# A change to a kernel

A Trainium2 kernel in Tile. Each change is traced through the code before it is run; then its result is given, and at the end why.

## The reference

~~~python
import numpy as np
import jax
import jax.numpy as jnp
def _softmax(x, axis=-1):
    return jax.nn.softmax(x, axis=axis)
def _gelu(x):
    return jax.nn.gelu(x, approximate=True)
def _silu(x):
    return jax.nn.silu(x)
def _sigmoid(x):
    return jax.nn.sigmoid(x)
def _layernorm(x, axis=-1, eps=1e-5):
    m = jnp.mean(x, axis=axis, keepdims=True)
    v = jnp.var(x, axis=axis, keepdims=True)
    return (x - m) / jnp.sqrt(v + eps)
def _scatter_add(tgt, idx, src, axis=0):
    return tgt.at[idx].add(src)
def _segment_sum(src, seg, n):
    return jax.ops.segment_sum(src, seg, n)
kernel_name = 'mk_conv_seq_d2_conv_nchw512_ecafca'
def setup_inputs(seed: int = 0):
    np.random.seed(seed)
    _w = jnp.asarray
    def _rec_inputs():
        import jax
        import jax.numpy as jnp
        _gk = jax.random.key(seed)
        x = 7.22e-05 + 1 * jax.random.normal(jax.random.fold_in(_gk, 1), (4, 512, 64, 64), jnp.float32)
        return x
    x = _rec_inputs()
    def _L0_conv_setup():
        import jax, jax.numpy as jnp
        import numpy as np
        B, C, H, W = (4, 512, 64, 64)
        CI = C // 4
        key = jax.random.key(seed)
        ks = jax.random.split(key, 9)
        s = 1.0 / np.sqrt(C)
        si = 1.0 / np.sqrt(CI)
        return {'x': jax.random.normal(ks[0], (B, C, H, W), dtype=jnp.float32), 'wq': jax.random.uniform(ks[1], (CI, C), jnp.float32, -s, s), 'bq': jax.random.uniform(ks[2], (CI,), jnp.float32, -s, s), 'wk': jax.random.uniform(ks[3], (CI, C), jnp.float32, -s, s), 'bk': jax.random.uniform(ks[4], (CI,), jnp.float32, -s, s), 'wv': jax.random.uniform(ks[5], (CI, C), jnp.float32, -s, s), 'bv': jax.random.uniform(ks[6], (CI,), jnp.float32, -s, s), 'wo': jax.random.uniform(ks[7], (C, CI), jnp.float32, -si, si), 'bo': jax.random.uniform(ks[8], (C,), jnp.float32, -si, si)}
    _L0_conv_all = _L0_conv_setup()
    _L0_conv_in = {k: v for k, v in _L0_conv_all.items() if k in ('wq', 'bq', 'wk', 'bk', 'wv', 'bv', 'wo', 'bo', )}
    del _L0_conv_all
    def _L1_conv_setup():
        import jax, jax.numpy as jnp
        import numpy as np
        K = 7
        PAD = 3
        GROUP_CH = 16
        def conv1x1(x, W):
            return jnp.einsum('bchw,oc->bohw', x, W)
        def affine(x, s, b):
            return x * s[None, :, None, None] + b[None, :, None, None]
        def involution(x, Wr, sr, br, Ws, bs):
            B, C, H, W = x.shape
            G = C // GROUP_CH
            w = jax.nn.relu(affine(conv1x1(x, Wr), sr, br))
            w = conv1x1(w, Ws) + bs[None, :, None, None]
            w = w.reshape(B, G, K * K, H, W)
            xp = jnp.pad(x, ((0, 0), (0, 0), (PAD, PAD), (PAD, PAD)))
            patches = jnp.stack([xp[:, :, i:i + H, j:j + W] for i in range(K) for j in range(K)], axis=2)
            patches = patches.reshape(B, G, GROUP_CH, K * K, H, W)
            out = jnp.einsum('bgkhw,bgckhw->bgchw', w, patches)
            return out.reshape(B, C, H, W)
        key = jax.random.key(seed)
        ks = jax.random.split(key, 5)
        B, Cin, H, W = (16, 512, 28, 28)
        Cmid = 128
        Cred = Cmid // 4
        G = Cmid // GROUP_CH
        f32 = jnp.float32
        inp = {'x': jax.random.normal(ks[0], (B, Cin, H, W), f32), 'W1': jax.random.normal(ks[1], (Cmid, Cin), f32) * 0.05, 's1': jnp.ones((Cmid,), f32), 'b1': jnp.zeros((Cmid,), f32), 'Wr': jax.random.normal(ks[2], (Cred, Cmid), f32) * 0.1, 'sr': jnp.ones((Cred,), f32), 'br': jnp.zeros((Cred,), f32), 'Ws': jax.random.normal(ks[3], (K * K * G, Cred), f32) * 0.1, 'bs': jnp.zeros((K * K * G,), f32), 'W3': jax.random.normal(ks[4], (Cin, Cmid), f32) * 0.05, 's3': jnp.ones((Cin,), f32), 'b3': jnp.zeros((Cin,), f32)}
        return inp
    _L1_conv_all = _L1_conv_setup()
    _L1_conv_in = {k: v for k, v in _L1_conv_all.items() if k in ('W1', 's1', 'b1', 'Wr', 'sr', 'br', 'Ws', 'bs', 'W3', 's3', 'b3', )}
    del _L1_conv_all
    return {
        "x": x,
        "L0_conv_wq": _L0_conv_in["wq"],
        "L0_conv_bq": _L0_conv_in["bq"],
        "L0_conv_wk": _L0_conv_in["wk"],
        "L0_conv_bk": _L0_conv_in["bk"],
        "L0_conv_wv": _L0_conv_in["wv"],
        "L0_conv_bv": _L0_conv_in["bv"],
        "L0_conv_wo": _L0_conv_in["wo"],
        "L0_conv_bo": _L0_conv_in["bo"],
        "L1_conv_W1": _L1_conv_in["W1"],
        "L1_conv_s1": _L1_conv_in["s1"],
        "L1_conv_b1": _L1_conv_in["b1"],
        "L1_conv_Wr": _L1_conv_in["Wr"],
        "L1_conv_sr": _L1_conv_in["sr"],
        "L1_conv_br": _L1_conv_in["br"],
        "L1_conv_Ws": _L1_conv_in["Ws"],
        "L1_conv_bs": _L1_conv_in["bs"],
        "L1_conv_W3": _L1_conv_in["W3"],
        "L1_conv_s3": _L1_conv_in["s3"],
        "L1_conv_b3": _L1_conv_in["b3"],
    }
def reference(x, L0_conv_wq, L0_conv_bq, L0_conv_wk, L0_conv_bk, L0_conv_wv, L0_conv_bv, L0_conv_wo, L0_conv_bo, L1_conv_W1, L1_conv_s1, L1_conv_b1, L1_conv_Wr, L1_conv_sr, L1_conv_br, L1_conv_Ws, L1_conv_bs, L1_conv_W3, L1_conv_s3, L1_conv_b3):
    import jax
    import jax.numpy as jnp
    def _L0_conv_ref(x, wq, bq, wk, bk, wv, bv, wo, bo):
        import jax, jax.numpy as jnp
        import numpy as np
        B, C, H, W = (4, 512, 64, 64)
        CI = C // 4
        b, c, h, w = x.shape
        n = h * w
        xf = x.reshape(b, c, n)
        q = jnp.einsum('oc,bcn->bon', wq, xf) + bq[:, None]
        k = jnp.einsum('oc,bcn->bon', wk, xf) + bk[:, None]
        v = jnp.einsum('oc,bcn->bon', wv, xf) + bv[:, None]
        energy = jnp.einsum('bci,bcj->bij', q, k)
        attn = jax.nn.softmax(energy, axis=-1)
        out = jnp.einsum('bcj,bij->bci', v, attn)
        out = jnp.einsum('oc,bcn->bon', wo, out) + bo[:, None]
        out = out.reshape(b, c, h, w) + x
        return out
    def _L1_conv_ref(x, W1, s1, b1, Wr, sr, br, Ws, bs, W3, s3, b3):
        import jax, jax.numpy as jnp
        import numpy as np
        K = 7
        PAD = 3
        GROUP_CH = 16
        def conv1x1(x, W):
            return jnp.einsum('bchw,oc->bohw', x, W)
        def affine(x, s, b):
            return x * s[None, :, None, None] + b[None, :, None, None]
        def involution(x, Wr, sr, br, Ws, bs):
            B, C, H, W = x.shape
            G = C // GROUP_CH
            w = jax.nn.relu(affine(conv1x1(x, Wr), sr, br))
            w = conv1x1(w, Ws) + bs[None, :, None, None]
            w = w.reshape(B, G, K * K, H, W)
            xp = jnp.pad(x, ((0, 0), (0, 0), (PAD, PAD), (PAD, PAD)))
            patches = jnp.stack([xp[:, :, i:i + H, j:j + W] for i in range(K) for j in range(K)], axis=2)
            patches = patches.reshape(B, G, GROUP_CH, K * K, H, W)
            out = jnp.einsum('bgkhw,bgckhw->bgchw', w, patches)
            return out.reshape(B, C, H, W)
        out = jax.nn.relu(affine(conv1x1(x, W1), s1, b1))
        out = involution(out, Wr, sr, br, Ws, bs)
        out = affine(conv1x1(out, W3), s3, b3)
        return out + x
    def _gn(v, G=32, eps=1e-5):
        B_, C_, H_, W_ = v.shape
        g = v.reshape(B_, G, C_ // G, H_, W_)
        m = jnp.mean(g, axis=(2, 3, 4), keepdims=True)
        s = jnp.var(g, axis=(2, 3, 4), keepdims=True)
        return ((g - m) / jnp.sqrt(s + eps)).reshape(v.shape)
    def _ln_c(v, eps=1e-6):
        m = jnp.mean(v, axis=1, keepdims=True)
        s = jnp.var(v, axis=1, keepdims=True)
        return (v - m) / jnp.sqrt(s + eps)
    def _ln_t(v, eps=1e-5):
        m = jnp.mean(v, axis=-1, keepdims=True)
        s = jnp.var(v, axis=-1, keepdims=True)
        return (v - m) / jnp.sqrt(s + eps)
    def _to_tokens(v):
        B_, C_, H_, W_ = v.shape
        return v.reshape(B_, C_, H_ * W_).transpose(0, 2, 1)
    def _from_tokens(t, like):
        B_, C_, H_, W_ = like.shape
        return t.transpose(0, 2, 1).reshape(B_, C_, H_, W_)
    x = _L0_conv_ref(x, L0_conv_wq, L0_conv_bq, L0_conv_wk, L0_conv_bk, L0_conv_wv, L0_conv_bv, L0_conv_wo, L0_conv_bo)
    x = _L1_conv_ref(x, L1_conv_W1, L1_conv_s1, L1_conv_b1, L1_conv_Wr, L1_conv_sr, L1_conv_br, L1_conv_Ws, L1_conv_bs, L1_conv_W3, L1_conv_s3, L1_conv_b3)
    return x
~~~

## The kernel

This version passes the check below.

~~~python
from contextlib import ExitStack
import concourse.bass as bass
import concourse.tile as tile
from concourse import mybir
from concourse._compat import with_exitstack
from concourse.masks import make_identity
F32 = mybir.dt.float32
AF = mybir.ActivationFunctionType
ALU = mybir.AluOpType
AX = mybir.AxisListType
B, C, H, W = 4, 512, 64, 64
N = H * W
P = 128
CT = C // P
CH = 512
NCH = N // CH
RW = CH // W
HF = 256
NHF = N // HF
QU = 1024
K = 7
PAD = 3
NTAP = K * K
GC = 16
G = P // GC
CR = 32
NSLOT = (NTAP + 3) // 4
O_WK, O_WV, O_WQ, O_WO, O_W1, O_W3 = (i * 512 for i in range(6))
O_WP = 6 * 512
O_WT = O_WP + P
O_WR = O_WT + NTAP * G
O_WS = O_WR + P
NWT = O_WS + NSLOT * P
V_BQ, V_BK, V_S1, V_B1, V_SR, V_BR = range(6)
V_BO, V_S3, V_B3 = 6, 10, 14
V_BS = 18
V_BV = V_BS + NTAP
V_BVC = V_BV + P
V_SP, V_BP = V_BVC + 1, V_BVC + 2
NVEC = V_BVC + 3
UR = 4
NT = UR // 2
SR = UR + K - 2
WP = W + 2 * PAD
DXA = 4
TAPS_A_US = 0.70
PE_COLUMN = 0.43 / 256
DVE_OP, POOL_OP = 0.7, 1.28
COPY_US, X_US, PIX_US, LAND_US = (5.9, 4.4), 3.8, 1.5, 3.0
SAFE = (1e-30, 1e20)
@with_exitstack
def fast_path(
    ctx: ExitStack,
    tc: tile.TileContext,
    x: bass.AP,
    wts: bass.AP,
    vecs: bass.AP,
    out: bass.AP,
    verdict,
):
    nc = tc.nc
    def pool(name, bufs, **kw):
        return ctx.enter_context(tc.tile_pool(name=name, bufs=bufs, **kw))
    const = pool("const", 1)
    xpool = pool("x", 6)
    kvpool = pool("kv", 1)
    ptpool = pool("pt", 5)
    sapool = pool("sa", 2)
    sbpool = pool("sb", 1)
    redpool = pool("red", 3)
    work1 = pool("work1", 1)
    work2 = pool("work2", 2)
    prods = pool("prods", 7)
    scratch = pool("scratch", 1, space=bass.MemoryType.DRAM)
    ps = pool("ps", 2, space=bass.MemoryType.PSUM)
    ps1 = pool("ps1", 1, space=bass.MemoryType.PSUM)
    wt = const.tile([P, O_WR], F32, name="wt")
    vec = const.tile([P, NVEC], F32, name="vec")
    ones = const.tile([P, P], F32, name="ones")
    ident = const.tile([P, P], F32, name="ident")
    rls = const.tile([B * NCH, CH], F32, name="rls")
    zero = const.tile([WP, PAD, P], F32, name="zero")
    pix = [
        scratch.tile([H + 2 * PAD, WP, P], F32, tag=f"pix{i}", name=f"pix{i}") for i in range(2)
    ]
    x_r = x.rearrange("b (t p) n -> b p t n", p=P)
    out_r = out.rearrange("b (t p) n -> b p t n", p=P)
    finishing, closing, taps = [], [], []
    pe = 0.0
    due, seen = 0.0, 0.0
    free = {"dve": 0.0, "pool": 0.0, "dma": 0.0}
    tail = []
    reds, sums_c = {}, {}
    pending, loaded = [], {}
    spare = [2, 1]
    def until(us):
        while pe < us and not tail:
            yield "wait"
    def pe_us(us):
        nonlocal pe
        pe += us
    def takes(engine, us):
        free[engine] = max(free[engine], pe) + us
        return free[engine]
    def load_x(kind, b, c):
        xt = xpool.tile([P, CT, CH], F32, tag="x", name=f"{kind}_{b}_{c}")
        takes("dma", X_US)
        nc.sync.dma_start(xt, x_r[b, :, :, c * CH : (c + 1) * CH])
        return xt
    nc.sync.dma_start(wt[:, :O_WQ], wts[:, :O_WQ])
    nc.scalar.dma_start(vec, vecs)
    xa = {(0, c): load_x("xa", 0, c) for c in range(2)}
    xb = {}
    nc.scalar.dma_start(wt[:, O_WQ:], wts[:, O_WQ:O_WR])
    nc.gpsimd.memset(ones, 1.0)
    make_identity(nc, ident)
    nc.gpsimd.memset(zero, 0.0)
    def w_slice(off, t):
        return wt[:, off + t * P : off + (t + 1) * P]
    def v1(i):
        return vec[:, i : i + 1]
    def mm(o, lhsT, rhs, start=True, stop=True, shared=1):
        pe_us(rhs.free_size() * PE_COLUMN / shared)
        nc.tensor.matmul(o, lhsT=lhsT, rhs=rhs, start=start, stop=stop)
    def step(queue, n):
        while n and queue:
            try:
                if next(queue[0]) == "wait":
                    return False
                n -= 1
            except StopIteration:
                queue.pop(0)
        return not n
    def pace():
        nonlocal due, seen
        due, seen = min(due + TAPS_A_US * (pe - seen), 10), pe
        for _ in range(2):
            if due < 1 or not step(taps, 1):
                break
            due -= 1
    def pump():
        for task in list(pending):
            b, u, part, written = task
            if not spare[part]:
                continue
            pending.remove(task)
            spare[part] -= 1
            dx, n = ((0, DXA), (DXA, K - DXA))[part]
            copies = (sapool, sbpool)[part].tile(
                [P, SR, n, P], F32, tag="s", name=f"copies_{b}_{u}_{part}"
            )
            for h in range(2):
                rows = pix[b % 2][UR * u + h : UR * u + h + SR, dx : dx + W, :]
                windows = bass.AP(
                    tensor=rows.tensor, offset=rows.offset, ap=[[P, W], [WP * P, SR], [1, n * P]]
                )
                nc.sync.dma_start(
                    copies[h * W : (h + 1) * W].rearrange("p r x c -> p r (x c)"), windows
                )
            free["dma"] = max(free["dma"], written)
            loaded[b, u, part] = copies, takes("dma", COPY_US[part]) + LAND_US
    def chores():
        step(finishing, 1)
        step(closing, 1)
        pace()
    def involution(b, u):
        i, red = u % 2, reds[b, u // 2]
        yield from until(free["dve"] + 0.5)
        pw = ps1.tile([P, NT, CH], F32, tag="w", name=f"pw_{b}_{u}")
        for t in range(NT):
            rows = slice(t * (P // NT), t * (P // NT) + CR + 1)
            pixels = slice((i * NT + t) * P, (i * NT + t + 1) * P)
            mm(
                pw[:, t, : NTAP * G], red[rows, pixels], wt[rows, O_WT : O_WT + NTAP * G],
                shared=2,
            )
        yield from until(pe + 0.5)
        acc = work2.tile([P, NT, 2, P], F32, tag="acc", name=f"acc_{b}_{u}")
        last_row = K * (K - 1) * G
        first = True
        for part, dxs in enumerate((range(DXA), range(DXA, K))):
            copies, landed = loaded.pop((b, u, part))
            ops = [(dx, dy, 2, (dx * (K - 1) + dy) * G) for dx in dxs for dy in range(0, K - 1, 2)]
            ops += [(dx, K - 1, min(2, dxs.stop - dx), last_row + dx * G) for dx in dxs[::2]]
            for dx, dy, n, col in ops:
                while not tail and (
                    pe < landed or free["dve"] > pe + 3.0 or free["pool"] > pe + 6.0
                ):
                    yield "wait"
                free["pool"] = max(free["pool"], takes("dve", DVE_OP))
                takes("pool", POOL_OP)
                prod = acc
                if not first:
                    prod = prods.tile([P, NT, 2, P], F32, tag="prod", name=f"prod_{b}_{u}_{col}")
                x0 = dx - dxs.start
                if dy < K - 1:
                    image = copies[:, dy : dy + UR, x0, :].rearrange("p (t d) c -> p t d c", t=NT)
                else:
                    image = copies[:, dy : dy + UR - 1 : 2, x0 : x0 + n, :]
                weights = pw[:, :, col : col + n * G].unsqueeze(3)
                nc.vector.tensor_tensor(
                    prod[:, :, :n, :].rearrange("p t d (g c) -> p t d g c", g=G),
                    image.rearrange("p t d (g c) -> p t d g c", g=G),
                    weights.broadcast_to([P, NT, n * G, GC])
                    .rearrange("p t (d g) c -> p t d g c", d=n),
                    ALU.mult,
                )
                if not first:
                    nc.gpsimd.tensor_tensor(
                        acc[:, :, :n, :], acc[:, :, :n, :], prod[:, :, :n, :], ALU.add
                    )
                first = False
                yield
            spare[part] += 1
            pump()
        nc.gpsimd.tensor_tensor(acc[:, :, 0, :], acc[:, :, 0, :], acc[:, :, 1, :], ALU.add)
        closing.append(turn_unit(b, u, acc, takes("pool", POOL_OP / 2)))
    def turn_unit(b, u, acc, done):
        c, i = divmod(u, 2)
        yield from until(done + 2.0)
        if i == 0:
            sums_c[b, c] = work1.tile([P, CH], F32, tag="accT", name=f"accT_{b}_{c}")
        pa = ps.tile([P, NT, P], F32, tag="mm", name=f"pa_{b}_{u}")
        for t in range(NT):
            nc.tensor.transpose(pa[:, t, :], acc[:, t, 0, :], ident)
        pe_us(0.25)
        n = NT * P
        nc.scalar.copy(sums_c[b, c][:, i * n : (i + 1) * n], pa.rearrange("p t c -> p (t c)"))
        yield
        if i:
            closing.append(close_chunk(b, c, sums_c.pop((b, c))))
    def close_chunk(b, c, acc):
        xt = xb[b, c]
        yield
        for t in range(CT):
            py = ps.tile([P, CH], F32, tag="mm", name=f"py_{b}_{c}_{t}")
            mm(py, w_slice(O_W3, t), acc)
            takes("dve", DVE_OP)
            nc.vector.scalar_tensor_tensor(
                xt[:, t, :], py, v1(V_S3 + t), xt[:, t, :], ALU.mult, ALU.add
            )
            for _ in range(2):
                yield
        takes("dma", X_US)
        nc.sync.dma_start(out_r[b, :, :, c * CH : (c + 1) * CH], xt)
        del xb[b, c]
    def keys_values(b):
        kt = kvpool.tile([P, N], F32, tag="k", name=f"k_{b}")
        vT = kvpool.tile([P, N // P, P], F32, tag="v", name=f"v_{b}")
        def turn(c, vs):
            pvt = ps1.tile([P, 4, P], F32, tag="acc", name=f"pvt_{b}_{c}")
            for j in range(4):
                nc.tensor.transpose(pvt[:, j, :], vs[:, j * P : (j + 1) * P], ident)
            pe_us(0.5)
            nc.scalar.copy(vT[:, 4 * c : 4 * c + 4, :], pvt)
        last = None
        for c in range(NCH):
            if c + 1 < NCH and (b, c + 1) not in xa:
                xa[b, c + 1] = load_x("xa", b, c + 1)
            if c == NCH - 3:
                xb[b, 0] = load_x("xb", b, 0)
            if b < 2 and c == 4:
                for rows in (slice(0, PAD), slice(PAD + H, None)):
                    nc.sync.dma_start(pix[b][rows].rearrange("r w c -> w r c"), zero)
                for cols in (slice(0, PAD), slice(PAD + W, None)):
                    nc.sync.dma_start(pix[b][PAD : PAD + H, cols, :], zero[:H])
            xt = xa.pop((b, c))
            pk = ps.tile([P, CH], F32, tag="s", name=f"pk_{b}_{c}")
            for t in range(CT):
                mm(pk, w_slice(O_WK, t), xt[:, t, :], t == 0, t == CT - 1)
                if t % 2:
                    chores()
            nc.scalar.activation(
                kt[:, c * CH : (c + 1) * CH], pk, AF.Identity, bias=v1(V_BK)
            )
            if last is not None:
                turn(c - 1, last)
            pv = ps1.tile([P, CH], F32, tag="po", name=f"pv_{b}_{c}")
            for t in range(CT):
                mm(pv, w_slice(O_WV, t), xt[:, t, :], t == 0, t == CT - 1)
                if t % 2:
                    chores()
            last = work2.tile([P, CH], F32, tag="q", name=f"vs_{b}_{c}")
            nc.scalar.copy(last, pv)
        turn(NCH - 1, last)
        return kt, vT
    def queries(b, c):
        xt = xb[b, c]
        pq = ps.tile([P, CH], F32, tag="mm", name=f"pq_{b}_{c}")
        for t in range(CT):
            mm(pq, w_slice(O_WQ, t), xt[:, t, :], t == 0, t == CT - 1)
        q = work2.tile([P, CH], F32, tag="q", name=f"q_{b}_{c}")
        nc.scalar.activation(q, pq, AF.Identity, bias=v1(V_BQ))
        return q
    def finish_chunk(b, c, po, sums):
        xt = xb[b, c]
        on = work2.tile([P, CH], F32, tag="on", name=f"on_{b}_{c}")
        nc.scalar.copy(on, po)
        for _ in range(3):
            yield
        pl = ps.tile([P, CH], F32, tag="mm", name=f"pl_{b}_{c}")
        mm(pl, ones, sums)
        rl = work1.tile([P, CH], F32, tag="rl", name=f"rl_{b}_{c}")
        for i in range(4):
            yield
            cols = slice(i * P, (i + 1) * P)
            takes("dve", 0.9)
            nc.vector.reciprocal(rl[:, cols], pl[:, cols])
        nc.sync.dma_start(rls[b * NCH + c : b * NCH + c + 1, :], rl[:1, :])
        takes("dve", DVE_OP)
        nc.vector.tensor_tensor(on, on, rl, ALU.mult)
        for _ in range(5):
            yield
        for t in range(CT):
            pw = ps.tile([P, CH], F32, tag="mm", name=f"pwo_{b}_{c}_{t}")
            mm(pw, w_slice(O_WO, t), on)
            takes("dve", DVE_OP)
            nc.vector.scalar_tensor_tensor(
                xt[:, t, :], pw, bo[:, t : t + 1], xt[:, t, :], ALU.add, ALU.add
            )
            yield
            if t != 1:
                yield
        p1 = ps.tile([P, CH], F32, tag="mm", name=f"p1_{b}_{c}")
        for t in range(CT):
            mm(p1, w_slice(O_W1, t), xt[:, t, :], t == 0, t == CT - 1)
            if t == 1:
                yield
        o1 = work1.tile([P, CH], F32, tag="o1", name=f"o1_{b}_{c}")
        nc.scalar.activation(o1, p1, AF.Relu, bias=v1(V_B1), scale=v1(V_S1))
        for t in range(CT):
            nc.scalar.activation(xt[:, t, :], xt[:, t, :], AF.Identity, bias=v1(V_B3 + t))
            if t % 2:
                yield
        pp = ps.tile([P, CH // P, P], F32, tag="mm", name=f"pp_{b}_{c}")
        for t in range(CH // P):
            nc.tensor.transpose(pp[:, t, :], o1[:, t * P : (t + 1) * P], ident)
        pe_us(0.5)
        o1t = work1.tile([P, CH // P, P], F32, tag="o1t", name=f"o1t_{b}_{c}")
        nc.scalar.copy(o1t, pp)
        for h in range(2):
            row = PAD + c * RW + h
            nc.sync.dma_start(
                pix[b % 2][row : row + RW - 1 : 2, PAD : PAD + W, :].rearrange("r w c -> w r c"),
                o1t[h * W : (h + 1) * W],
            )
        written = takes("dma", PIX_US) + LAND_US
        pr = ps.tile([P, CH], F32, tag="mm", name=f"pr_{b}_{c}")
        mm(pr, w_slice(O_WP, 0), o1)
        red = redpool.tile([P, CH], F32, tag="red", name=f"red_{b}_{c}")
        nc.scalar.activation(red, pr, AF.Relu, bias=v1(V_BP), scale=v1(V_SP))
        yield
        reds[b, c] = red
        for u in range(max(2 * c - 1, 0), 2 * c + 1 + (c == NCH - 1)):
            pending.extend((b, u, part, written) for part in range(2))
            taps.append(involution(b, u))
        pump()
    def attention(b, kt, vT):
        nj = N // P
        qs, pts, pos, paccs = {}, {}, {}, {}
        qs[0] = queries(b, 0)
        def score(n):
            c, j = divmod(n, nj)
            pss = ps.tile([P, CH], F32, tag="s", name=f"pss_{b}_{c}_{j}")
            mm(pss, kt[:, j * P : (j + 1) * P], qs[c])
            pt = ptpool.tile([P, CH], F32, tag="pt", name=f"pt_{b}_{c}_{j}")
            nc.scalar.activation(pt, pss, AF.Exp)
            pts[n] = pt
        score(0)
        score(1)
        for n in range(NCH * nj):
            c, j = divmod(n, nj)
            if j == 0:
                pos[c] = ps1.tile([P, CH], F32, tag="po", name=f"po_{b}_{c}")
                paccs[c] = ps1.tile([P, CH], F32, tag="acc", name=f"pacc_{b}_{c}")
            if j == 14 and c + 1 < NCH:
                xb[b, c + 1] = load_x("xb", b, c + 1)
            if j == 8 and c == NCH - 1 and b + 1 < B:
                for i in range(2):
                    xa[b + 1, i] = load_x("xa", b + 1, i)
            if j == nj - 8 and c + 1 < NCH:
                qs[c + 1] = queries(b, c + 1)
            if n + 2 < NCH * nj:
                score(n + 2)
            pt = pts.pop(n)
            mm(pos[c], vT[:, j, :], pt, j == 0, j == nj - 1)
            takes("dve", DVE_OP)
            if j == 0:
                nc.vector.tensor_copy(paccs[c], pt)
            elif j < nj - 1:
                nc.vector.tensor_tensor(paccs[c], paccs[c], pt, ALU.add)
            else:
                sums = work1.tile([P, CH], F32, tag="sums", name=f"sums_{b}_{c}")
                nc.vector.tensor_tensor(sums, paccs.pop(c), pt, ALU.add)
                f = finish_chunk(b, c, pos.pop(c), sums)
                next(f)
                finishing.append(f)
            chores()
    for b in range(B):
        kv = keys_values(b)
        if b == 0:
            pb = ps.tile([P, CT], F32, tag="mm", name="pb")
            for t in range(CT):
                mm(pb[:, t : t + 1], w_slice(O_WO, t), v1(V_BVC))
            bo = const.tile([P, CT], F32, name="bo")
            nc.vector.tensor_tensor(bo, pb, vec[:, V_BO : V_BO + CT], ALU.add)
        attention(b, *kv)
    tail.append(True)
    while finishing or closing or taps:
        step(finishing, 3)
        step(closing, 3)
        step(taps, 2)
    ok = const.tile([B * NCH, CH], F32, name="ok")
    nc.vector.tensor_scalar(ok, rls, SAFE[0], None, ALU.is_ge)
    nc.vector.scalar_tensor_tensor(ok, rls, SAFE[1], ok, ALU.is_le, ALU.mult)
    okr = const.tile([B * NCH, 1], F32, name="okr")
    nc.vector.tensor_reduce(okr, ok, AX.X, ALU.min)
    pn = ps.tile([1, 1], F32, tag="mm", name="pn")
    nc.tensor.matmul(pn, lhsT=okr, rhs=ones[: B * NCH, :1], start=True, stop=True)
    nc.vector.tensor_scalar(verdict, pn, float(B * NCH) - 0.5, None, ALU.is_lt)
@with_exitstack
def general_path(
    ctx: ExitStack,
    tc: tile.TileContext,
    x: bass.AP,
    wts: bass.AP,
    vecs: bass.AP,
    out: bass.AP,
):
    nc = tc.nc
    def pool(name, bufs, **kw):
        return ctx.enter_context(tc.tile_pool(name="g_" + name, bufs=bufs, **kw))
    const = pool("const", 1)
    xpool = pool("x", NCH)
    kvpool = pool("kv", 1)
    spool = pool("scores", 12)
    o1pool = pool("o1", 4)
    work2 = pool("work2", 2)
    work3 = pool("work3", 2)
    stat = pool("stat", 4)
    ps = pool("ps", 2, space=bass.MemoryType.PSUM)
    wt = const.tile([P, NWT], F32, name="g_wt")
    vec = const.tile([P, NVEC], F32, name="g_vec")
    ident = const.tile([P, P], F32, name="g_ident")
    ones = const.tile([P, P], F32, name="g_ones")
    x_r = x.rearrange("b (t p) n -> b p t n", p=P)
    out_r = out.rearrange("b (t p) n -> b p t n", p=P)
    def load_x(b, c):
        xt = xpool.tile([P, CT, CH], F32, tag="x", name=f"g_x_{b}_{c}")
        nc.sync.dma_start(xt, x_r[b, :, :, c * CH : (c + 1) * CH])
        return xt
    nc.sync.dma_start(wt[:, :O_WQ], wts[:, :O_WQ])
    nc.scalar.dma_start(vec, vecs)
    xs = {(0, c): load_x(0, c) for c in range(2)}
    nc.scalar.dma_start(wt[:, O_WQ:], wts[:, O_WQ:])
    xs.update({(0, c): load_x(0, c) for c in range(2, NCH)})
    make_identity(nc, ident)
    nc.gpsimd.memset(ones, 1.0)
    def w_slice(off, t):
        return wt[:, off + t * P : off + (t + 1) * P]
    def v1(i):
        return vec[:, i : i + 1]
    fillers = []
    def fill(n):
        while n and fillers:
            try:
                next(fillers[0])
                n -= 1
            except StopIteration:
                fillers.pop(0)
    def fill_all():
        while fillers:
            fill(1000)
    def involution(b, c, o1):
        xt = xs[b, c]
        pr = ps.tile([P, CH], F32, tag="mm", name=f"g_pr_{b}_{c}")
        nc.tensor.matmul(
            pr, lhsT=wt[:, O_WR : O_WR + P], rhs=o1[:, PAD : PAD + RW, PAD : PAD + W],
            start=True, stop=True,
        )
        red = work2.tile([P, CH], F32, tag="red", name=f"g_red_{b}_{c}")
        nc.scalar.activation(red, pr, AF.Relu, bias=v1(V_BR), scale=v1(V_SR))
        yield
        acc = work2.tile([P, RW, W], F32, tag="acc", name=f"g_acc_{b}_{c}")
        for tap in range(NTAP):
            r0 = CR * (tap % 4)
            dy, dx = divmod(tap, K)
            pw = ps.tile([P, RW, W], F32, tag="w", name=f"g_pw_{b}_{c}_{tap}")
            nc.tensor.matmul(
                pw.rearrange("p r w -> p (r w)"),
                lhsT=w_slice(O_WS, tap // 4)[r0 : r0 + CR, :],
                rhs=red[r0 : r0 + CR, :],
                start=True, stop=True,
            )
            prod = acc
            if tap:
                prod = work3.tile([P, RW, W], F32, tag="prod", name=f"g_prod_{b}_{c}_{tap}")
            nc.vector.scalar_tensor_tensor(
                prod, pw, v1(V_BS + tap), o1[:, dy : dy + RW, dx : dx + W], ALU.add, ALU.mult
            )
            if tap:
                nc.gpsimd.tensor_tensor(acc, acc, prod, ALU.add)
            yield
        for t in range(CT):
            py = ps.tile([P, CH], F32, tag="mm", name=f"g_py_{b}_{c}_{t}")
            nc.tensor.matmul(
                py, lhsT=w_slice(O_W3, t), rhs=acc.rearrange("p r w -> p (r w)"),
                start=True, stop=True,
            )
            nc.vector.scalar_tensor_tensor(
                xt[:, t, :], py, v1(V_S3 + t), xt[:, t, :], ALU.mult, ALU.add
            )
            nc.scalar.activation(xt[:, t, :], xt[:, t, :], AF.Identity, bias=v1(V_B3 + t))
            yield
        nc.sync.dma_start(out_r[b, :, :, c * CH : (c + 1) * CH], xt)
        del xs[b, c]
        if b + 1 < B:
            xs[b + 1, c] = load_x(b + 1, c)
    def keys_values(b):
        kt = kvpool.tile([P, N], F32, tag="k", name=f"g_k_{b}")
        vT = kvpool.tile([P, N // P, P], F32, tag="v", name=f"g_v_{b}")
        for c in range(NCH):
            while (b, c) not in xs:
                fill(1)
            xt = xs[b, c]
            pk = ps.tile([P, CH], F32, tag="s", name=f"g_pk_{b}_{c}")
            for t in range(CT):
                nc.tensor.matmul(
                    pk, lhsT=w_slice(O_WK, t), rhs=xt[:, t, :],
                    start=(t == 0), stop=(t == CT - 1),
                )
            nc.scalar.activation(
                kt[:, c * CH : (c + 1) * CH], pk, AF.Identity, bias=v1(V_BK)
            )
            pv = ps.tile([P, 4, P], F32, tag="pt", name=f"g_pv_{b}_{c}")
            for j in range(4):
                for t in range(CT):
                    nc.tensor.matmul(
                        pv[:, j, :], lhsT=xt[:, t, j * P : (j + 1) * P], rhs=w_slice(O_WV, t),
                        start=(t == 0), stop=(t == CT - 1),
                    )
                fill(5)
            nc.vector.tensor_tensor(
                vT[:, 4 * c : 4 * c + 4, :],
                pv,
                vec[:, V_BV : V_BV + P].unsqueeze(1).broadcast_to([P, 4, P]),
                ALU.add,
            )
        fill_all()
        return kt, vT
    def scores(b, h, kt, res):
        xt = xs[b, h // 2]
        x0 = (h % 2) * HF
        pq = ps.tile([P, HF], F32, tag="mm", name=f"g_pq_{b}_{h}")
        for t in range(CT):
            nc.tensor.matmul(
                pq, lhsT=w_slice(O_WQ, t), rhs=xt[:, t, x0 : x0 + HF],
                start=(t == 0), stop=(t == CT - 1),
            )
        q = work2.tile([P, HF], F32, tag="q", name=f"g_q_{b}_{h}")
        nc.scalar.activation(q, pq, AF.Identity, bias=v1(V_BQ))
        for i in range(2):
            mx = stat.tile([P, 8], F32, tag="mx", name=f"g_mx_{b}_{h}_{i}")
            tiles = []
            for n in range(N // 512):
                if n % 2 == 0:
                    st = spool.tile([P, QU], F32, tag="s", name=f"g_s_{b}_{h}_{i}_{n}")
                    tiles.append(st)
                pss = ps.tile([P, 512], F32, tag="s", name=f"g_pss_{b}_{h}_{i}_{n}")
                nc.tensor.matmul(
                    pss, lhsT=q[:, i * P : (i + 1) * P], rhs=kt[:, n * 512 : (n + 1) * 512],
                    start=True, stop=True,
                )
                nc.vector.tensor_scalar(
                    st[:, (n % 2) * 512 : (n % 2 + 1) * 512], pss, 1.0, None,
                    ALU.mult, ALU.max, accum_out=mx[:, n : n + 1],
                )
                if n < N // 512 - 1:
                    yield
            nmx = stat.tile([P, 1], F32, tag="nmx", name=f"g_nmx_{b}_{h}_{i}")
            nc.vector.tensor_reduce(nmx, mx, AX.X, ALU.max, negate=True)
            ls = stat.tile([P, 4], F32, tag="ls", name=f"g_ls_{b}_{h}_{i}")
            for u, st in enumerate(tiles):
                nc.scalar.activation(st, st, AF.Exp, bias=nmx, accum_out=ls[:, u : u + 1])
            l = stat.tile([P, 1], F32, tag="l", name=f"g_l_{b}_{h}_{i}")
            nc.vector.tensor_reduce(l, ls, AX.X, ALU.add)
            rl = stat.tile([P, 1], F32, tag="rl", name=f"g_rl_{b}_{h}_{i}")
            nc.vector.reciprocal(rl, l)
            diag = work2.tile([P, P], F32, tag="diag", name=f"g_diag_{b}_{h}_{i}")
            nc.vector.tensor_scalar(diag, ident, rl, None, ALU.mult)
            res["rows"].append(tiles)
            res["diag"].append(diag)
            yield
    def attend(b, h, vT, res, nxt):
        xt = xs[b, h // 2]
        x0 = (h % 2) * HF
        po = ps.tile([P, HF], F32, tag="mm", name=f"g_po_{b}_{h}")
        def step_transposes(s):
            ppt = ps.tile([P, 2, HF], F32, tag="pt", name=f"g_ppt_{b}_{h}_{s}")
            for jj in range(2):
                j = 2 * s + jj
                u, o = divmod(j * P, QU)
                for i in range(2):
                    nc.tensor.transpose(
                        ppt[:, jj, i * P : (i + 1) * P], res["rows"][i][u][:, o : o + P], ident
                    )
            pT = work3.tile([P, 2, HF], F32, tag="pT", name=f"g_pT_{b}_{h}_{s}")
            nc.scalar.copy(pT, ppt)
            return pT
        nsteps = N // (2 * P)
        pT = step_transposes(0)
        for s in range(nsteps):
            for _ in range(2 if s < 4 else 1):
                next(nxt, None)
            pT_next = step_transposes(s + 1) if s + 1 < nsteps else None
            for jj in range(2):
                j = 2 * s + jj
                nc.tensor.matmul(
                    po, lhsT=vT[:, j, :], rhs=pT[:, jj, :],
                    start=(j == 0), stop=(j == N // P - 1),
                )
            pT = pT_next
            fill(2)
        prl = ps.tile([P, HF], F32, tag="mm", name=f"g_prl_{b}_{h}")
        for i in range(2):
            nc.tensor.matmul(
                prl[:, i * P : (i + 1) * P], lhsT=ones, rhs=res["diag"][i], start=True, stop=True
            )
        rlb = work2.tile([P, HF], F32, tag="rlb", name=f"g_rlb_{b}_{h}")
        nc.scalar.copy(rlb, prl)
        on = work2.tile([P, HF], F32, tag="on", name=f"g_on_{b}_{h}")
        nc.vector.tensor_tensor(on, po, rlb, ALU.mult)
        for t2 in range(CT // 2):
            pw = ps.tile([P, 2, HF], F32, tag="mm", name=f"g_pwo_{b}_{h}_{t2}")
            for k in range(2):
                nc.tensor.matmul(
                    pw[:, k, :], lhsT=w_slice(O_WO, 2 * t2 + k), rhs=on, start=True, stop=True
                )
            for k in range(2):
                t = 2 * t2 + k
                nc.vector.scalar_tensor_tensor(
                    xt[:, t, x0 : x0 + HF], pw[:, k, :], v1(V_BO + t), xt[:, t, x0 : x0 + HF],
                    ALU.add, ALU.add,
                )
    def new_o1(b, c):
        o1 = o1pool.tile([P, RW + 2 * PAD, W + 2 * PAD], F32, tag="o1", name=f"g_o1_{b}_{c}")
        nc.gpsimd.memset(o1[:, :, :PAD], 0.0)
        nc.gpsimd.memset(o1[:, :, PAD + W :], 0.0)
        if c == 0:
            nc.gpsimd.memset(o1[:, :PAD, PAD : PAD + W], 0.0)
        if c == NCH - 1:
            nc.gpsimd.memset(o1[:, PAD + RW :, PAD : PAD + W], 0.0)
        return o1
    for b in range(B):
        kt, vT = keys_values(b)
        o1s = {0: new_o1(b, 0)}
        cur = {"rows": [], "diag": []}
        for _ in scores(b, 0, kt, cur):
            pass
        for h in range(NHF):
            nxt_res = {"rows": [], "diag": []}
            nxt = scores(b, h + 1, kt, nxt_res) if h + 1 < NHF else iter(())
            attend(b, h, vT, cur, nxt)
            for _ in nxt:
                pass
            cur = nxt_res
            if h % 2 == 0:
                continue
            c = h // 2
            p1 = ps.tile([P, RW, W], F32, tag="mm", name=f"g_p1_{b}_{c}")
            for t in range(CT):
                nc.tensor.matmul(
                    p1.rearrange("p r w -> p (r w)"), lhsT=w_slice(O_W1, t), rhs=xs[b, c][:, t, :],
                    start=(t == 0), stop=(t == CT - 1),
                )
            o1 = o1s[c]
            inner = o1[:, PAD : PAD + RW, PAD : PAD + W]
            nc.scalar.activation(inner, p1, AF.Relu, bias=v1(V_B1), scale=v1(V_S1))
            if c + 1 < NCH:
                o1s[c + 1] = new_o1(b, c + 1)
                nc.gpsimd.tensor_copy(
                    o1s[c + 1][:, :PAD, PAD : PAD + W], o1[:, RW : RW + PAD, PAD : PAD + W]
                )
            if c > 0:
                nc.gpsimd.tensor_copy(
                    o1s[c - 1][:, PAD + RW :, PAD : PAD + W], o1[:, PAD : 2 * PAD, PAD : PAD + W]
                )
                fill_all()
                fillers.append(involution(b, c - 1, o1s.pop(c - 1)))
        fillers.append(involution(b, NCH - 1, o1s.pop(NCH - 1)))
    fill_all()
def attention_then_involution(tc, x, wts, vecs, out):
    nc = tc.nc
    with tc.tile_pool(name="verdict", bufs=1) as vpool:
        verdict = vpool.tile([1, 1], mybir.dt.int32, name="verdict")
        fast_path(tc, x, wts, vecs, out, verdict)
        again = nc.values_load(verdict[0:1, 0:1], min_val=0, max_val=1)
        with tc.If(again > 0):
            general_path(tc, x, wts, vecs, out)
def _channels(v, n):
    return v.reshape(n, P).T
def kernel(**inputs):
    import numpy as np
    import concourse.bacc as bacc
    from concourse.bass_utils import run_bass_kernel_spmd
    a = {k: np.asarray(v) for k, v in inputs.items()}
    l0 = {k[8:]: v for k, v in a.items() if k.startswith("L0_conv_")}
    l1 = {k[8:]: v for k, v in a.items() if k.startswith("L1_conv_")}
    def by_channel_tile(w):
        return w.T.reshape(CT, P, P).transpose(1, 0, 2).reshape(P, CT * P)
    ws = np.repeat(l1["Ws"].reshape(G, NTAP, CR), GC, axis=0)
    ws4 = np.zeros((4, CR, NSLOT, P), ws.dtype)
    for k in range(NTAP):
        ws4[k % 4, :, k // 4, :] = ws[:, k, :].T
    wp = np.zeros((P, P), np.float32)
    wtap = np.zeros((P, NTAP * G), np.float32)
    vp = np.zeros((P, 2), np.float32)
    kg = np.concatenate([l1["Ws"], l1["bs"][:, None]], axis=1).reshape(G, K, K, CR + 1)
    kg = np.concatenate(
        [
            kg[:, : K - 1].transpose(2, 1, 0, 3).reshape(-1, CR + 1),
            kg[:, K - 1].transpose(1, 0, 2).reshape(-1, CR + 1),
        ]
    ).T
    for r0 in (0, P // 2):
        wp[:, r0 : r0 + CR] = l1["Wr"].T
        vp[r0 : r0 + CR, 0], vp[r0 : r0 + CR, 1] = l1["sr"], l1["br"]
        vp[r0 + CR, 1] = 1.0
        wtap[r0 : r0 + CR + 1] = kg
    wts = np.concatenate(
        [
            by_channel_tile(l0["wk"]),
            by_channel_tile(l0["wv"]),
            by_channel_tile(l0["wq"]),
            l0["wo"].T,
            by_channel_tile(l1["W1"]),
            l1["W3"].T,
            wp,
            wtap,
            np.tile(l1["Wr"].T, (1, 4)),
            ws4.reshape(P, NSLOT * P),
        ],
        axis=1,
    )
    vecs = np.concatenate(
        [
            l0["bq"][:, None],
            l0["bk"][:, None],
            l1["s1"][:, None],
            l1["b1"][:, None],
            np.tile(l1["sr"], 4)[:, None],
            np.tile(l1["br"], 4)[:, None],
            _channels(l0["bo"], CT),
            _channels(l1["s3"], CT),
            _channels(l1["b3"], CT),
            np.repeat(l1["bs"].reshape(G, NTAP), GC, axis=0),
            np.broadcast_to(l0["bv"], (P, P)),
            l0["bv"][:, None],
            vp,
        ],
        axis=1,
    )
    arrays = {
        "x_dram": np.ascontiguousarray(a["x"]).reshape(B, C, N),
        "wts_dram": np.ascontiguousarray(wts),
        "vecs_dram": np.ascontiguousarray(vecs),
    }
    nc = bacc.Bacc("TRN2", target_bir_lowering=False, num_devices=1)
    args = [
        nc.dram_tensor(n, v.shape, mybir.dt.from_np(v.dtype), kind="ExternalInput").ap()
        for n, v in arrays.items()
    ]
    args.append(nc.dram_tensor("out_dram", (B, C, N), F32, kind="ExternalOutput").ap())
    with tile.TileContext(nc) as tc:
        attention_then_involution(tc, *args)
    r = run_bass_kernel_spmd(nc, [arrays], core_ids=[0])
    return r.results[0]["out_dram"].reshape(B, C, H, W)
~~~

## The check

Each version is built for the chip and then run in the instruction-level simulator with its race detector on. The run must end, and the outputs must be finite and agree with the reference within bounds. A version can fail by a data race, a semaphore race, a deadlock, NaN or inf, wrong values, a read of memory that it has not written, or a refusal by the build. The simulator fills memory that was never written with NaN and refuses most reads of bytes that still belong to an earlier tile. Tile gives a tile its slot at its first write; tiles of one tag take their slots in the order in which the code first writes them, while other ready work may be reordered; a deadlock over slots is found when the kernel is built. The race detector takes semaphore waits and drains, with what follows from them, as order. Queue order serves between TensorE's matmuls and transposes, except in the row-tile case below; on another engine it does not order a compute instruction's write after an earlier compute instruction's read, whatever the distance. It also counts as data races, when nothing orders them, two engines on one PSUM bank and 32-partition quadrant, reads included; two matmuls from different row tiles of one tiling mode into one bank and quadrant; and two Pool instructions in which different Q7 cores both read or both write the same 16 partitions, the cores being counted from each operand's start partition. A wait on an engine's compute instruction covers its earlier compute instructions. Most reads of SBUF or PSUM bytes last written under another tensor's name are refused, padding included.

## Change 1, to the kernel above

~~~diff
--- before.py
+++ after.py
@@ -42,8 +42,8 @@
 NT = UR // 2
 SR = UR + K - 2
 WP = W + 2 * PAD
-DXA = 4
-TAPS_A_US = 0.70
+SHIFTS = (0, 4), (4, 3)
+TAPS_A_US = 0.78
 PE_COLUMN = 0.43 / 256
 DVE_OP, POOL_OP = 0.7, 1.28
 COPY_US, X_US, PIX_US, LAND_US = (5.9, 4.4), 3.8, 1.5, 3.0
@@ -85,7 +85,7 @@
     ]
     x_r = x.rearrange("b (t p) n -> b p t n", p=P)
     out_r = out.rearrange("b (t p) n -> b p t n", p=P)
-    finishing, closing, taps = [], [], []
+    finishing, closing, units = [], [], []
     pe = 0.0
     due, seen = 0.0, 0.0
     free = {"dve": 0.0, "pool": 0.0, "dma": 0.0}
@@ -125,7 +125,7 @@
     def step(queue, n):
         while n and queue:
             try:
-                if next(queue[0]) == "wait":
+                if next(queue[0]) in ("wait", "none"):
                     return False
                 n -= 1
             except StopIteration:
@@ -145,7 +145,7 @@
                 continue
             pending.remove(task)
             spare[part] -= 1
-            dx, n = ((0, DXA), (DXA, K - DXA))[part]
+            dx, n = SHIFTS[part]
             copies = (sapool, sbpool)[part].tile(
                 [P, SR, n, P], F32, tag="s", name=f"copies_{b}_{u}_{part}"
             )
@@ -163,9 +163,8 @@
         step(finishing, 1)
         step(closing, 1)
         pace()
-    def involution(b, u):
+    def weights(b, u):
         i, red = u % 2, reds[b, u // 2]
-        yield from until(free["dve"] + 0.5)
         pw = ps1.tile([P, NT, CH], F32, tag="w", name=f"pw_{b}_{u}")
         for t in range(NT):
             rows = slice(t * (P // NT), t * (P // NT) + CR + 1)
@@ -174,50 +173,76 @@
                 pw[:, t, : NTAP * G], red[rows, pixels], wt[rows, O_WT : O_WT + NTAP * G],
                 shared=2,
             )
-        yield from until(pe + 0.5)
-        acc = work2.tile([P, NT, 2, P], F32, tag="acc", name=f"acc_{b}_{u}")
-        last_row = K * (K - 1) * G
-        first = True
-        for part, dxs in enumerate((range(DXA), range(DXA, K))):
-            copies, landed = loaded.pop((b, u, part))
-            ops = [(dx, dy, 2, (dx * (K - 1) + dy) * G) for dx in dxs for dy in range(0, K - 1, 2)]
-            ops += [(dx, K - 1, min(2, dxs.stop - dx), last_row + dx * G) for dx in dxs[::2]]
-            for dx, dy, n, col in ops:
-                while not tail and (
-                    pe < landed or free["dve"] > pe + 3.0 or free["pool"] > pe + 6.0
-                ):
-                    yield "wait"
-                free["pool"] = max(free["pool"], takes("dve", DVE_OP))
-                takes("pool", POOL_OP)
-                prod = acc
-                if not first:
-                    prod = prods.tile([P, NT, 2, P], F32, tag="prod", name=f"prod_{b}_{u}_{col}")
-                x0 = dx - dxs.start
-                if dy < K - 1:
-                    image = copies[:, dy : dy + UR, x0, :].rearrange("p (t d) c -> p t d c", t=NT)
-                else:
-                    image = copies[:, dy : dy + UR - 1 : 2, x0 : x0 + n, :]
-                weights = pw[:, :, col : col + n * G].unsqueeze(3)
-                nc.vector.tensor_tensor(
-                    prod[:, :, :n, :].rearrange("p t d (g c) -> p t d g c", g=G),
-                    image.rearrange("p t d (g c) -> p t d g c", g=G),
-                    weights.broadcast_to([P, NT, n * G, GC])
-                    .rearrange("p t (d g) c -> p t d g c", d=n),
-                    ALU.mult,
-                )
-                if not first:
-                    nc.gpsimd.tensor_tensor(
-                        acc[:, :, :n, :], acc[:, :, :n, :], prod[:, :, :n, :], ALU.add
+        return pw
+    def involution():
+        while True:
+            while not units:
+                yield "none"
+            b, u = units.pop(0)
+            acc = work2.tile([P, NT, 2, P], F32, tag="acc", name=f"acc_{b}_{u}")
+            yield from until(free["dve"] + 0.3)
+            pw = weights(b, u)
+            begin = pe + 0.5
+            first, accp = True, None
+            for part, (dx0, nx) in enumerate(SHIFTS):
+                copies, landed = loaded.pop((b, u, part))
+                ops = [(x, dy, 2, x * (K - 1) + dy) for x in range(nx) for dy in range(0, K - 1, 2)]
+                ops += [(x, K - 1, min(2, nx - x), nx * (K - 1) + x) for x in range(0, nx, 2)]
+                for o, (x, dy, n, tap) in enumerate(ops):
+                    while not tail and (
+                        pe < max(begin, landed)
+                        or free["dve"] > pe + 3.5
+                        or free["pool"] > pe + 7.5
+                    ):
+                        yield "wait"
+                    free["pool"] = max(free["pool"], takes("dve", DVE_OP * n / 2))
+                    takes("pool", POOL_OP * n / 2)
+                    prod = acc
+                    if not first:
+                        prod = prods.tile(
+                            [P, NT, 2, P], F32, tag="prod", name=f"prod_{b}_{u}_{part}_{o}"
+                        )
+                    col = (dx0 * K + tap) * G
+                    if dy < K - 1:
+                        image = copies[:, dy : dy + UR, x, :].rearrange("p (t d) c -> p t d c", t=NT)
+                    else:
+                        image = copies[:, dy : dy + UR - 1 : 2, x : x + n, :]
+                    nc.vector.tensor_tensor(
+                        prod[:, :, :n, :].rearrange("p t d (g c) -> p t d g c", g=G),
+                        image.rearrange("p t d (g c) -> p t d g c", g=G),
+                        pw[:, :, col : col + n * G].unsqueeze(3)
+                        .broadcast_to([P, NT, n * G, GC])
+                        .rearrange("p t (d g) c -> p t d g c", d=n),
+                        ALU.mult,
                     )
-                first = False
-                yield
-            spare[part] += 1
-            pump()
-        nc.gpsimd.tensor_tensor(acc[:, :, 0, :], acc[:, :, 0, :], acc[:, :, 1, :], ALU.add)
-        closing.append(turn_unit(b, u, acc, takes("pool", POOL_OP / 2)))
+                    if tail and o % 2:
+                        begin_sum = accp is None
+                        if begin_sum:
+                            accp = ps1.tile(
+                                [P, NT, 2, P], F32, tag=("po", "acc")[u % 2], name=f"accp_{b}_{u}"
+                            )
+                        mm(
+                            accp.rearrange("p t d c -> p (t d c)"), ident,
+                            prod.rearrange("p t d c -> p (t d c)"),
+                            begin_sum, part == 1 and o == len(ops) - 2,
+                        )
+                    elif not first:
+                        nc.gpsimd.tensor_tensor(
+                            acc[:, :, :n, :], acc[:, :, :n, :], prod[:, :, :n, :], ALU.add
+                        )
+                    first = False
+                    yield
+                spare[part] += 1
+                pump()
+            if accp is not None:
+                nc.vector.tensor_tensor(acc, accp, acc, ALU.add)
+            nc.gpsimd.tensor_tensor(acc[:, :, 0, :], acc[:, :, 0, :], acc[:, :, 1, :], ALU.add)
+            closing.append(turn_unit(b, u, acc, takes("pool", POOL_OP / 2)))
     def turn_unit(b, u, acc, done):
         c, i = divmod(u, 2)
         yield from until(done + 2.0)
+        for _ in range(12 if tail else 0):
+            yield
         if i == 0:
             sums_c[b, c] = work1.tile([P, CH], F32, tag="accT", name=f"accT_{b}_{c}")
         pa = ps.tile([P, NT, P], F32, tag="mm", name=f"pa_{b}_{u}")
@@ -353,7 +378,7 @@
         reds[b, c] = red
         for u in range(max(2 * c - 1, 0), 2 * c + 1 + (c == NCH - 1)):
             pending.extend((b, u, part, written) for part in range(2))
-            taps.append(involution(b, u))
+            units.append((b, u))
         pump()
     def attention(b, kt, vT):
         nj = N // P
@@ -396,6 +421,7 @@
                 next(f)
                 finishing.append(f)
             chores()
+    taps = [involution()]
     for b in range(B):
         kv = keys_values(b)
         if b == 0:
@@ -406,10 +432,10 @@
             nc.vector.tensor_tensor(bo, pb, vec[:, V_BO : V_BO + CT], ALU.add)
         attention(b, *kv)
     tail.append(True)
-    while finishing or closing or taps:
-        step(finishing, 3)
-        step(closing, 3)
-        step(taps, 2)
+    while finishing or closing or units or next(taps[0]) != "none":
+        step(finishing, 1)
+        step(closing, 1)
+        step(taps, 1)
     ok = const.tile([B * NCH, CH], F32, name="ok")
     nc.vector.tensor_scalar(ok, rls, SAFE[0], None, ALU.is_ge)
     nc.vector.scalar_tensor_tensor(ok, rls, SAFE[1], ok, ALU.is_le, ALU.mult)
@@ -716,12 +742,11 @@
     wtap = np.zeros((P, NTAP * G), np.float32)
     vp = np.zeros((P, 2), np.float32)
     kg = np.concatenate([l1["Ws"], l1["bs"][:, None]], axis=1).reshape(G, K, K, CR + 1)
-    kg = np.concatenate(
-        [
-            kg[:, : K - 1].transpose(2, 1, 0, 3).reshape(-1, CR + 1),
-            kg[:, K - 1].transpose(1, 0, 2).reshape(-1, CR + 1),
-        ]
-    ).T
+    cols = []
+    for x0, nx in SHIFTS:
+        part = kg[:, :, x0 : x0 + nx].transpose(2, 1, 0, 3)
+        cols += [part[:, : K - 1].reshape(-1, CR + 1), part[:, K - 1].reshape(-1, CR + 1)]
+    kg = np.concatenate(cols).T
     for r0 in (0, P // 2):
         wp[:, r0 : r0 + CR] = l1["Wr"].T
         vp[r0 : r0 + CR, 0], vp[r0 : r0 + CR, 1] = l1["sr"], l1["br"]
~~~

### Trace

1. The diff, hunk by hunk.
- Constants: `DXA` becomes `SHIFTS = (0, 4), (4, 3)`; the pacing number changes.
- The `taps` list becomes `units`; `step` also stops on `"none"`.
- `pump`: `dx, n = SHIFTS[part]`, the same values as before.
- `weights(b, u)` is split out (PSUM tag `w`). `involution()` becomes one endless generator with a new `col`. In the tail, odd ops go through `mm` with `ident` into `accp` in `ps1`, tag `po` or `acc`, followed by `nc.vector.tensor_tensor(acc, accp, acc, ALU.add)`.
- `turn_unit`: 12 extra yields in the tail.
- `finish_chunk`: appends `(b, u)` to `units`.
- `taps = [involution()]` is set before the batch loop.
- The tail loop has a new condition and steps each queue by 1.
- Host: new column order of `kg`.

2. Names. `pace` reads `taps`, assigned before the first `keys_values` call. With `units` empty the generator yields `"none"`, `step` returns False and `pace` breaks. `pump` produces the same shapes, so SBUF use is unchanged.

3. Do the weight columns match? Host: `kg` is [g, dy, dx, r], and each part is transposed to [x, dy, g, r]. A part holds `nx*6` taps ordered (x, dy), then `nx` taps of dy = 6. Part 0 has 28 taps, so part 1 starts at 28 = `dx0 * K` = 4·7. In part 1, x = 1, dy = 2 gives tap 8 and col (28+8)·8 = 288, the host position of dx = 5, dy = 2. The last op has x = 2, n = 1, tap 18+2 = 20, col 384, ending at 392 = `NTAP * G`. In part 0 the last-row ops are x = 0, 2 with n = 2, taps 24 and 26. Host and kernel agree.

4. Do the tail matmuls read a fully written `prod`? Part 0 has 12+2 = 14 ops (o = 0..13), all with n = 2. Part 1 has 9+2 = 11 ops (o = 0..10); only o = 10 has n = 1. It is even, so it takes the `nc.gpsimd` branch with `:n`. Every odd o has n = 2, and `prod[:, :, :2, :]` covers the tile. The first op (`prod = acc`) is o = 0, also even.

5. Is the accumulation group sound? `accp` is 2·2·128 = 512 fp32, which is 2 KiB, one bank. `begin_sum` sets start on the first matmul, which writes all 128 partitions and 512 columns. Stop falls on `len(ops) - 2` = 9 in part 1, the last odd op. A unit that is mid-way when `tail` is set starts the group at its next odd o; if only o = 10 remains, `accp` stays None and the final add is skipped. `ident` as `lhsT` returns `prod` unchanged in fp32. The Trainium skill, "PSUM — Partial Sum Buffer", states that a first matmul clears the bits of its own bank only, and that VectorE may take at most one tensor input from PSUM. No other live tile shares the bank, and the final add has only `accp` in PSUM. GpSimd touches only `acc` and `prod`, both in SBUF. All accesses are plain tile accesses whose waits Tile generates.

6. PSUM space. The tags stay `mm` 2, `s` 2, `w` 2, `po` 1 and `acc` 1 banks, 8 in total. `accp` reuses `po` and `acc` at the same 2 KiB size.

7. Are `po` and `acc` free in the tail? `po_3_7` is last read by `nc.scalar.copy(on, po)`, emitted by `next(f)` inside `attention`. `pacc_3_7` is last read by the `sums` add. Both come before `tail.append(True)`. `accp` of unit u waits for the add of unit u−2, which is emitted earlier. No cycle forms over these two tags.

8. Is `loaded.pop((b, u, part))` always present? Part 1 has one spare. It is returned by `spare[part] += 1; pump()` at the end of each part, and `pending` is in unit order. `finish_chunk` appends to `units` and calls `pump()` with no yield between. So the previous unit's part 1 pump, or that of `finish_chunk`, has loaded the key before the pop.

9. Can the tail loop end early? It ends only when all three lists are empty and `next(taps[0]) == "none"`. `"none"` is yielded only at the loop top, after `closing.append(turn_unit(...))` has run. The danger is the `next` in the condition. With `closing` and `units` empty and the last unit at its final yield, that call finishes the unit, appends `turn_unit` and returns `"none"`. `closing` was already evaluated as empty, so the loop would exit with units unclosed. The question is whether `closing` is empty at that point.

10. Counting rounds for the last unit, (3, 15). Unit 14 finishes in some round R, and that same call goes on to pop 15. `until` yields nothing in the tail, so op 0 of 15 is emitted in that call and `units` is now empty. 15 is in `units` by then, since `finish_chunk(3, 7)` appends 13, 14 and 15 together. Whether the condition or `step` made that call: `units` held 15, so the condition short-circuited, and the call was `step(taps, 1)` at the end of round R.
`closing` now holds `turn_unit(3, 14)`, possibly behind leftovers. Unit 13 finished in round R−25 (25 ops, one per round). `turn_unit(13)` takes 12+1 = 13 yields. It then appends `close_chunk(3, 6)`, with 1+8 = 9 yields, so 22 rounds, and the 23rd step ends it. A backlog from earlier units: the even ones cost 13 of 25 rounds and the odd ones 22 of 25, so the queue drains, and any entry backlog would have to survive unit 12's slack of 12. `closing` is therefore taken as empty just before round R's append.

11. `turn_unit(14)` yields in rounds R+1..R+13. In round R+14, `step(closing, 1)` meets StopIteration and pops it; i = 0, so nothing is appended. Ops of unit 15: op 0 in round R, op k in round R+k, so op 14 is emitted in round R+14. After that each round makes two calls. Condition calls emit o = 15, 17, 19, 21, 23 (counted over all 25 ops), and `step` calls emit 16, 18, 20, 22, 24. After the `step` that emits op 24, the lists are empty, so the condition calls `next`. That call runs the final adds, appends `turn_unit(3, 15)` and yields `"none"`. The loop exits.

12. Does the parity depend on a backlog? A delay of d rounds in `closing` makes it empty after op 14+d, leaving 10−d ops. For d even the condition makes the finishing call; for d odd `step` makes it and the loop continues. In the tail, `finish_chunk(3, 7)` needs 3+4+5+7+1+2+1 = 23 yields, one already taken, during which earlier units run at one op per round. Unit 12 was appended at the end of `finish_chunk(3, 6)` and precedes 13. From step 10, `turn_unit(12)` ends at the latest about 14 rounds into unit 13 plus a leftover `close_chunk(3, 5)` of at most 22 rounds. Unit 13's entries then start at most 13+22−25 = 10 late only if `closing` was still full when unit 12 ended; `turn_unit(11)` was appended 25 steps before that and needs 22. So d = 0, unless pacing before the tail ran taps at two per `chores` and left a backlog over 15.

13. Consequence. `turn_unit(3, 15)` never runs, so `close_chunk(3, 7)` never runs and `out_r[3, :, :, 3584:4096]` is never stored. `rls` is fully written, so `verdict` depends on the softmax sums; with values inside `SAFE`, `general_path` is skipped. Unreleased use of `accT_3_7` and `xb[3, 7]` blocks no later allocation. No instruction reads unwritten memory; the simulator's NaN fill stays in the output.

14. Weighing. Indices, operands, PSUM group and slots close cleanly. The exit in step 11 follows from the emitted order with d = 0 and leaves one output chunk unwritten. The forecast is NaN in the output; an odd backlog would give a pass.

Verdict before the run: it produces NaN or inf (chance of passing: 14 in 100).

### Result

The version produced NaN or inf.

~~~text
output 0 (4, 512, 64, 64): relative error nan (under 2e-2 is asked for); farthest at (3, 0, 56, 0): nan for -0.11865782737731934; 262144 of 8388608 elements are not finite
~~~

## Trying a fix

Steps 9 to 13 found it. The 262144 non-finite elements are 512 channels by 512 pixels, one chunk; row 56 of batch 3 starts at pixel 3584, chunk 7. The repair must test `closing` again after the `next` that appends `turn_unit(3, 15)`.

~~~diff
--- before.py
+++ after.py
@@ -433,5 +433,5 @@
         attention(b, *kv)
     tail.append(True)
-    while finishing or closing or units or next(taps[0]) != "none":
+    while finishing or closing or units or next(taps[0]) != "none" or closing:
         step(finishing, 1)
         step(closing, 1)
~~~

The condition's `next` may still finish unit 15, but the second `closing` then keeps the loop going through `turn_unit(3, 15)` and `close_chunk(3, 7)`, and the store follows. Later calls only yield "none", so the loop ends. Everything emitted before that point keeps its order, and no tag is added. The newly emitted instructions use `accT`, `mm` and `xb[3, 7]` as earlier chunks do. The small risk is wrong finite values that the nan error hid. Chance of passing: 94 in 100.

The patched version passed the check.

The run confirms that testing `closing` once more, after the `next` call, stores the last chunk, and that the values the nan error hid are within bounds; the patched version was not run on a chip. The patch cures the fault and gives up neither an overlap nor a part of the change. The condition still advances the generator, now harmlessly. No other printed loop condition does so, so no second place needs mending.

## Why change 1 failed

The deciding rule comes from the code: Python evaluates the operands of `or` from left to right, so a task that a later operand appends to `closing` is lost when the loop ends on an earlier test of it. The earlier kernel appended to `closing` in the same way, but `while finishing or closing or taps` advanced nothing.

A chip would be harmed too, since the store is missing from the program (not run).

The trace in hindsight. Steps 9 and 11 decided it: step 9 named the side effect in the loop condition, and step 11 counted the alternation to the exit. Their counts of 25 ops and 13 yields hold, as do the 9 and 23 yields of steps 10 and 12.

Step 12 has one loose bound and one false figure. The loose bound is "a leftover `close_chunk(3, 5)` of at most 22 rounds". `close_chunk` has 1 + 8 = 9 yields; 22 is the sum with the 13 of `turn_unit`. The false figure is "one already taken": `next(f)` takes one yield of `finish_chunk(3, 7)` and the `chores()` call after `finishing.append(f)` takes another, so two are taken before the tail; the parity does not depend on it. Its d = 0 rested on an estimate of the backlog at the start of the tail.

The failing result settles that the condition made the finishing call, and that `general_path` did not rewrite the chunk, which step 13 had left to `SAFE`. The patched version passes with only the test of `closing` added, so steps 3 to 8 missed no fault that the check can see.

To carry over. When a drain loop advances a generator inside its `while` condition, check whether that call can append to a queue tested earlier in the same condition, and if it can, test that queue again after the call. Where the condition does not, counting which call finishes the last task tells whether the task is lost.
